# A change to a kernel

A Trainium2 kernel in raw Bass. Each change is traced through the code before it is run; then its result is given, and at the end why.

## The inputs

From the reference program:

~~~python
kernel_name = 'mk_xattn_ffn_d4_seqx_r4_3cb82f'
~~~

The reference program's inputs, by name, type and shape:

~~~text
x: float32 [8, 256, 256]
ctx_1024: float32 [8, 256, 256]
mask_BxSxS2_ik1: int32 [8, 256, 256]
L0_xattn_Wq: float32 [256, 256]
L0_xattn_bq: float32 [256]
L0_xattn_Wk: float32 [256, 256]
L0_xattn_bk: float32 [256]
L0_xattn_Wv: float32 [256, 256]
L0_xattn_bv: float32 [256]
L0_xattn_Wo: float32 [256, 256]
L0_xattn_bo: float32 [256]
L0_ffn_W1: float32 [1024, 256]
L0_ffn_b1: float32 [1024]
L0_ffn_W2: float32 [256, 1024]
L0_ffn_b2: float32 [256]
L1_xattn_ln_g: float32 [256]
L1_xattn_ln_b: float32 [256]
L1_xattn_Wq: float32 [256, 1024]
L1_xattn_Wkv: float32 [256, 2048]
L1_xattn_Wm: float32 [256, 1024]
L1_xattn_Wo: float32 [1024, 256]
L1_xattn_bo: float32 [256]
L1_ffn_gate_w1: float32 [256, 256]
L1_ffn_gate_b1: float32 [256]
L1_ffn_gate_w2: float32 [8, 256]
L1_ffn_gate_b2: float32 [8]
L1_ffn_W1: float32 [1024, 256]
L1_ffn_b1: float32 [1024]
L1_ffn_W2: float32 [256, 1024]
L1_ffn_b2: float32 [256]
L1_ffn_TW1: float32 [8, 1024, 256]
L1_ffn_Tb1: float32 [8, 1024]
L1_ffn_TW2: float32 [8, 256, 1024]
L1_ffn_Tb2: float32 [8, 256]
L2_xattn_Wq: float32 [256, 256]
L2_xattn_bq: float32 [256]
L2_xattn_Wk: float32 [256, 256]
L2_xattn_bk: float32 [256]
L2_xattn_Wv: float32 [256, 256]
L2_xattn_bv: float32 [256]
L2_xattn_Wg: float32 [256, 256]
L2_xattn_bg: float32 [256]
L2_xattn_Wo: float32 [256, 256]
L2_xattn_bo: float32 [256]
L2_ffn_sg: float32 [704, 256]
L2_ffn_su: float32 [704, 256]
L2_ffn_sd: float32 [256, 704]
L2_ffn_rg: float32 [7, 704, 256]
L2_ffn_ru: float32 [7, 704, 256]
L2_ffn_rd: float32 [7, 256, 704]
L2_ffn_wr: float32 [7, 256]
L2_ffn_rb: float32 [7]
L3_xattn_w_cq: float32 [256]
L3_xattn_b_cq: float32 []
L3_xattn_w_c: float32 [256]
L3_xattn_b_c: float32 []
L3_xattn_w_q: float32 [256]
L3_xattn_b_q: float32 []
L3_xattn_W_l: float32 [256, 1024]
L3_xattn_b_l: float32 [256]
L3_ffn_norm_weight: float32 [256]
L3_ffn_gate_w: float32 [8, 256]
L3_ffn_w1: float32 [8, 512, 256]
L3_ffn_b1: float32 [8, 512]
L3_ffn_w2: float32 [8, 256, 512]
L3_ffn_b2: float32 [8, 256]
~~~

## The kernel

This version passes the check below. Parts that the changes do not touch are left out, as marked.

~~~python
from contextlib import ExitStack
import concourse.bass as bass
from concourse import mybir
F32 = mybir.dt.float32
F32R = mybir.dt.float32r
BF16 = mybir.dt.bfloat16
I32 = mybir.dt.int32
U32 = mybir.dt.uint32
ALU = mybir.AluOpType
ACT = mybir.ActivationFunctionType
AX = mybir.AxisListType
P = 128
B, S, D = 8, 256, 256
TOK = B * S
NT = TOK // P
TPB = S // P
GROUP = NT // 2
KD = D // P
# ... lines 19 to 27 left out
NE = 8
# ... lines 29 to 42 left out
def semaphores(nc, ctx, stage, names):
    names = names.split()
    free = sorted(nc.free_semaphores)
    first = next(n for n in free if all(n + i in free for i in range(len(names))))
    sems = [nc.alloc_semaphore(f"{stage}_{n}", first + i) for i, n in enumerate(names)]
    def end():
        nc.all_engine_barrier(sems_to_clear=range(first, first + len(sems)))
        for s in sems:
            nc.release_semaphore(s)
    ctx.callback(end)
    return sems
def x_tile(sh, t):
    return sh.X[:, bass.ds(t * D, D)]
def x_batch(sh, b):
    return sh.X[:, bass.ds(b * TPB * D, TPB * D)]
def tiles(ap, n=TPB):
    return ap.rearrange("p (t d) -> p t d", t=n)
def over_tiles(ap, n=TPB):
    return ap.unsqueeze(1).to_broadcast([P, n, ap.shape[1]])
def layernorm_vector(dve, sh, src, dst, stats, stats_ready, rstd_ready, normed, b, eps=LN_EPS, per=1, k=0, n=TPB):
    layernorm_statistics(dve, sh, src, stats, stats_ready, b, eps, per, k, n)
    layernorm_apply(dve, sh, src, dst, rstd_ready, normed, b, per, k, n)
def layernorm_statistics(dve, sh, src, stats, stats_ready, b, eps=LN_EPS, per=1, k=0, n=TPB):
    for t in range(n):
        ins = dve.bn_stats(sh.bn6[:, t, :], src(t))
    ins.then_inc(stats, 1)
    dve.wait_ge(stats, b * (3 * per) + 3 * k + 1)
    dve.sem_inc(stats, 1)
    for t in range(n):
        ins = dve.bn_aggr(sh.mv[:, t, :], sh.bn6[:, t, :])
# ... lines 73 to 75 left out
def layernorm_apply(dve, sh, src, dst, rstd_ready, normed, b, per=1, k=0, n=TPB):
    dve.wait_ge(rstd_ready, b * per + k + 1)
    for t in range(n):
        ins = dve.tensor_scalar(dst[:, t, :], src(t), sh.mv[:, t, 0:1], sh.rstd[:, t:t + 1], ALU.subtract, ALU.mult)
    ins.then_inc(normed, 1)
def layernorm_pool(pool, sh, stats_ready, rstd_ready, k, n=TPB):
    pool.wait_ge(stats_ready, k + 1)
    pool.tensor_tensor(sh.rstd[:, 0:n], sh.var[:, 0:n], sh.minus_half[:, 0:n], ALU.pow).then_inc(rstd_ready, 1)
def transpose_batch(pe, sh, out, src, n_rows=TPB, n_cols=KD):
# ... lines 85 to 88 left out
def product(pe, out, lhsT, rhs):
    n = len(lhsT)
    for k in range(n):
        ins = pe.matmul(out, lhsT[k], rhs[k], start=(k == 0), stop=(k == n - 1))
    return ins
# ... lines 94 to 98 left out
        ins = pe.matmul(out, lhsT[k][1], rhs[k][0], start=False, stop=(k == n - 1))
    return ins
def stage_start(nc, sh, d):
    with ExitStack() as ctx:
        zeroed, made = semaphores(nc, ctx, "st", "zeroed made")
        block = ctx.enter_context(nc.Block())
        @block.gpsimd
        def _(pool):
            pool.memset(sh.ident[:], 0.0).then_inc(zeroed, 1)
            pool.wait_ge(zeroed, 1)
            pool.affine_select(out=sh.ident[:], in_=sh.ident[:], compare_op=ALU.not_equal, fill=1.0, base=0,
# ... lines 110 to 114 left out
            pool.tensor_copy(sh.ident16[:], sh.ident[:]).then_inc(made, 1)
            pool.wait_ge(made, 5)
def layer0_ffn(nc, sh, ctx):
    def sb(name, shape, dt=F32):
        return ctx.enter_context(nc.sbuf_tensor("b_" + name, shape, dt))
    ff = Shared()
    ff.w, ff.wq = sb("w", [P, 2, KD * F0]), sb("wq", [P, 2, KD * F0], BF16)
# ... lines 122 to 134 stand in the diff
        sp.dma_start(dst, d[name]).then_inc(ff.w_loaded, 16)
def ffn_sum_weights(dve, ff, k):
    dve.wait_ge(ff.w_loaded, 4 * 16)
# ... lines 138 to 141 left out
def ffn_scale_weights(dve, sh, ff):
    dve.wait_ge(ff.total_ps, 1)
    dve.tensor_scalar(ff.wscale[:], sh.bank[0][:, 0:2], 1.0 / (D * F0), QEPS, ALU.mult, ALU.max).then_inc(ff.chain, 1)
    dve.wait_ge(ff.chain, 2)
    dve.reciprocal(ff.winv[:], ff.wscale[:]).then_inc(ff.chain, 1)
    dve.wait_ge(ff.chain, 3)
    for k in range(2):
        dve.tensor_scalar(ff.w[:, k], ff.w[:, k], ff.winv[:, k:k + 1], ROUND, ALU.mult, ALU.add).then_inc(ff.chain, 1)
def ffn_ternary(dve, ff, k, bounded, ready):
    dve.wait_ge(ff.chain, 5)
    dve.tensor_scalar(ff.w[:, k], ff.w[:, k], ROUND, 1.0, ALU.subtract, ALU.min).then_inc(bounded, 1)
    dve.wait_ge(bounded, 1)
    dve.tensor_scalar(ff.wq[:, k], ff.w[:, k], -1.0, None, ALU.max).then_inc(ready, 1)
def ffn_quantize(dve, wscale, b, x, absmax, inv, scale, k, rounded, steps, ready):
    dve.tensor_reduce(absmax[:], x[:], AX.X, ALU.max, apply_absolute_value=True).then_inc(steps, 1)
    dve.wait_ge(steps, b * 4 + 1)
    dve.tensor_scalar(absmax[:], absmax[:], QEPS, None, ALU.max).then_inc(steps, 1)
    dve.wait_ge(steps, b * 4 + 2)
    dve.tensor_scalar(scale[:], absmax[:], wscale[:, k:k + 1], 1.0 / QB, ALU.mult, ALU.mult)
    dve.reciprocal(inv[:], absmax[:]).then_inc(steps, 1)
    dve.wait_ge(steps, b * 4 + 3)
    dve.tensor_scalar(inv[:], inv[:], QB, None, ALU.mult).then_inc(steps, 1)
    dve.wait_ge(steps, b * 4 + 4)
    for t in range(TPB):
        dve.tensor_scalar(rounded[:, t], x[:, t], inv[:, t:t + 1], ROUND, ALU.mult, ALU.add).then_inc(ready, 1)
def ffn_statistics(dve, sh, ff, b):
    layernorm_statistics(dve, sh, lambda t: x_tile(sh, b * TPB + t), ff.stats, ff.stats_ready, b)
# ... lines 169 to 175 stand in the diff
    pool.tensor_scalar(rounded[:, t], rounded[:, t], ROUND + QB, ROUND - QB - 1.0, ALU.min, ALU.max).then_inc(ready, 1)
def ffn_take_in(pool, sh, ff, b):
    layernorm_pool(pool, sh, ff.stats_ready, ff.rstd_ready, b)
    for t in range(TPB):
        ffn_clamp(pool, ff, b, ff.xr, t, ff.xr_rounded, ff.xr_ready)
def ffn_integers(act, ff, b, rounded, q, rounded_ready, ready):
    for t in range(TPB):
        act.wait_ge(rounded_ready, b * TPB + t + 1)
        act.activation(q[:, t], rounded[:, t], ACT.Identity, bias=ff.unround[:, 0:1]).then_inc(ready, 1)
def stage_l0(nc, sh, d):
    with ExitStack() as ctx:
        ff = layer0_ffn(nc, sh, ctx)
        l0_attention(nc, sh, d, ff)
        l0_ffn(nc, sh, d, ff)
def l0_attention(nc, sh, d, ff):
    with ExitStack() as ctx:
        def sb(name, shape, dt=F32):
            return ctx.enter_context(nc.sbuf_tensor("a_" + name, shape, dt))
# ... lines 194 to 202 left out
        mask, lowered = sb("mask", [P, TPB, S], I32), sb("lowered", [P, 2, TPB * S])
        xn, xnT = sb("xn", [P, TPB, D]), sb("xnT", [P, 2, KD, S], F32R)
# ... lines 205 to 211 left out
        (kq_loaded, wv_loaded, wo_loaded, w_high, w_ready, bias_ready, v_cleared, first_x_loaded, x_loaded, ctx_loaded, mask_loaded, lowered_ready,
         ctx_high, ctx_ready, stats, stats_ready, rstd_ready, xn_ready, job_ps, job_high, q_bias_ready, job_ready, v_high, v_ready,
         s_ps, s_read, max_ready, exp_ready, rsums_ready, probs_ready, probsT_ps, probsT_high, probsT_ready, values_ps, att_ready,
         bo_added, x_done) = semaphores(
# ... lines 216 to 219 left out
        bank, psum = sh.bank, sh.psum
# ... lines 221 to 226 left out
        SLOTS = {0: ("turn", 0), 1: ("out", 0), 2: ("v", 0), 3: ("kq", 0), 4: ("kq", 1), 6: ("kq", 2), 7: ("kq", 3)}
# ... lines 228 to 493 left out
        def _(pe):
# ... lines 495 to 539 left out
            def turn(U):
# ... lines 541 to 569 left out
            for U in range(UNITS + 1):
                if U < UNITS:
                    turn(U)
# ... lines 573 to 582 left out
def l0_ffn(nc, sh, d, ff):
    with ExitStack() as ctx:
        def sb(name, shape, dt=F32):
            return ctx.enter_context(nc.sbuf_tensor("b_" + name, shape, dt))
        KF = F0 // P
        wq, wscale, b1, b2 = ff.wq, ff.wscale, ff.b1, ff.b2
# ... lines 589 to 680 stand in the diff
                    for c in range(KD):
                        at = (t * KD + c) * P
# ... lines 683 to 695 stand in the diff
                        ins = pe.transpose(hqT_p[t][:].bitcast(BF16)[:, c * P:(c + 1) * P], hq[:, t, c * P:(c + 1) * P], sh.ident16[:])
                    ins.then_inc(ff.hqT_ps, 1)
                pe.wait_ge(ff.out_read, b)
                for t in range(TPB):
                    pe.wait_ge(ff.hqT_ready, b * TPB + t + 1)
# ... lines 701 to 716 stand in the diff
            return ctx.enter_context(nc.sbuf_tensor("c_" + name, shape, dt))
        SK = 2 * S
        KC = SK // P
        HR = H // 2
        MR = HR * DH1 // P
# ... lines 722 to 726 left out
        w_stage = sb("w_stage", [P, 2, 4, KD, P])
        w_split = sb("w_split", [P, 2, 4, KD, MR * P], F32R)
# ... lines 729 to 731 left out
        x1, xn = sb("x1", [P, TPB, D]), sb("xn", [P, TPB, D])
# ... lines 733 to 739 left out
        w_loaded = semaphores(nc, ctx, "c", "w_loaded0 w_loaded1")
        (s_loaded, w_high, w_ready, ctx_loaded, ctx_high, ctx_ready, x_high, x_ready, stats, stats_ready,
         rstd_ready, xn_ready, xnT_ready, job_ps, job_high, job_ready, mem_ready, first_turned, s_ps, max_ready, exp_ready, rsums_ready, probs_ready,
         probsT_ps, probsT_high, probsT_ready, values_ps, other_ready, att_ready, x_done) = semaphores(
            nc, ctx, "c", "s_loaded w_high w_ready ctx_loaded ctx_high ctx_ready x_high x_ready stats stats_ready "
            "rstd_ready xn_ready xnT_ready job_ps job_high job_ready mem_ready first_turned s_ps max_ready exp_ready rsums_ready probs_ready "
            "probsT_ps probsT_high probsT_ready values_ps other_ready att_ready x_done")
        bank, psum = sh.bank, sh.psum
# ... lines 748 to 751 left out
        SLOTS = {(0, 1): ("v", 2), (1, 0): ("v", 3), (1, 1): ("kx", 0), (2, 1): ("q", 0), (3, 0): ("km", 0), (3, 1): ("out", 0),
# ... lines 753 to 756 left out
        def plan(kind, n, r, where, slot=None):
# ... lines 758 to 869 left out
        def _(dve):
# ... lines 871 to 886 left out
            def add_out(n):
                _, t, r, where, _, _ = jobs[n]
                b, half = r % B, r // B
                ps = bank[where][:, 0:D]
                if turn_of(n) is not None:
                    dve.wait_ge(xnT_ready, KD * turn_of(n) + t + 1)
                if r < 0:
                    dve.wait_ge(job_ready, n)
                    dve.sem_inc(job_ready, 1)
                    return
                dve.wait_ge(job_ps, n + 1)
                xt = x_tile(sh, b * TPB + t)
                if half == 0:
                    dve.tensor_tensor(xt, xt, ps, ALU.add).then_inc(job_ready, 1)
                    dve.wait_ge(job_ready, n + 1)
                    dve.tensor_tensor(xt, xt, bo[:], ALU.add).then_inc(x_done, 1)
                else:
                    dve.wait_ge(x_done, b * TPB + t + 1)
                    dve.tensor_tensor(xt, xt, ps, ALU.add).then_inc(job_ready, 1)
# ... lines 906 to 1079 left out
        def _(pe):
# ... lines 1081 to 1144 left out
            def turn(U):
# ... lines 1146 to 1189 left out
def stage_l1_ffn(nc, sh, d):
    with ExitStack() as ctx:
        def sb(name, shape, dt=F32):
            return ctx.enter_context(nc.sbuf_tensor("d_" + name, shape, dt))
# ... lines 1194 to 1209 left out
        xn = m1[:, 0, 0:2].rearrange("p a (b d) -> p (a b) d", d=D)
# ... lines 1211 to 1222 left out
        bank = sh.bank
# ... lines 1224 to 1382 left out
def stage_l2_attention(nc, sh, d):
    with ExitStack() as ctx:
        def sb(name, shape, dt=F32):
            return ctx.enter_context(nc.sbuf_tensor("e_" + name, shape, dt))
# ... lines 1387 to 1389 left out
        xn = sb("xn", [P, 2 * TPB, D])
        v, probs, xo = [sb(n, [P, 2, TPB, D]) for n in ("v", "probs", "xo")]
        ctxT, xnT, qT, kT, gate, probsT, att = [sb(n, [P, 2, KD, S]) for n in ("ctxT", "xnT", "qT", "kT", "gate", "probsT", "att")]
        negmax, sums, rsums = sb("negmax", [P, 2, TPB]), sb("sums", [P, 2, TPB]), sb("rsums", [P, 2, TPB])
        w_loaded, bias_ready, stats, stats_ready, rstd_ready, xn_ready = semaphores(
# ... lines 1395 to 1402 left out
        g_p, s_p, probsT_p, att_p, out_p = xnT_p, k_p, v_p, q_p, xnT_p
# ... lines 1404 to 1502 left out
        def _(pe):
# ... lines 1504 to 1521 left out
            def do_pair(i, last):
# ... lines 1523 to 1550 left out
                for a in range(2):
# ... lines 1552 to 1555 left out
                    ins.then_inc(out_ps[a], 1)
# ... lines 1557 to 1563 left out
def experts(nc, sh, d, tag, layer, width, gated):
    with ExitStack() as ctx:
        def sb(name, shape, dt=F32):
            return ctx.enter_context(nc.sbuf_tensor(f"{tag}_{name}", shape, dt))
        NR = E2 if gated else E3
        OWN, LAST = (7, 9) if gated else (0, 0)
        TILES = (2 * TOK + NR * (P - 1)) // P
        ALL = OWN + TILES + LAST
        SLOTS = 2 if gated else 4
        SEQ = NR + (2 if gated else 0)
        XB, YB = 4, 4
        NC = -(-width // P)
        NIN = 2 if gated else 1
        WIN, WCOLS = NIN * KD * width, NIN * KD * width + NC * D
        PER = NIN * width
        HW = NC * P
        w_stage = sb("w_stage", [P, WCOLS])
        w_split = sb("w_split", [P, SLOTS, 2, WCOLS], F32R)
        wr, small = sb("wr", [P, KD, NE]), sb("small", [P, NE])
        if not gated:
            nw, b2, wtsT = sb("nw", [P, KD]), sb("b2", [NE, D]), sb("wtsT", [NE, TOK])
            ms, rms = sb("ms", [P, GROUP]), sb("rms", [P, GROUP])
            b1, b1_rows = sb("b1", [P, NE, NC]), sb("b1_rows", [P, NE, NC * P])
            square = b1_rows[:, 0:NE // 2].rearrange("p e (t d) -> p (e t) d", d=D)
            wt1, wt2, wts = sb("wt1", [P, NT, NE]), sb("wt2", [P, NT, NE]), sb("wts", [P, NT, NE])
        iota_i, iota, iota_t = sb("iota_i", [P, TILES], I32), sb("iota", [P, NE]), sb("iota_t", [P, TILES])
        tri, same, mask = sb("tri", [P, P]), sb("same", [P, NE]), sb("mask", [P, P + NE])
        upto = sb("upto", [P, NE, NE])
        xn = sb("xn", [P, NT, D])
        xnT = sb("xnT", [P, 2, KD, TOK], F32R)
        wr_split = sb("wr_split", [P, KD, 2, NE], F32R)
        logits, top, topi, topf = sb("logits", [P, NT, NE]), sb("top", [P, NT, 8]), sb("topi", [P, NT, 8], U32), sb("topf", [P, NT, 8])
        dl, rw1, rw2 = sb("dl", [P, NT]), sb("rw1", [P, NT]), sb("rw2", [P, NT])
# ... lines 1597 to 1602 stand in the diff
        xs, xT = sb("xs", [P, XB, D]), sb("xT", [P, 2, 2, D], F32R)
        act_out, h = sb("act_out", [P, 2, 832 if gated else HW]), sb("h", [P, 2, HW])
        hT = sb("hT", [P, 2, 2, HW], F32R)
        y = sb("y", [P, YB, D])
        spare = w_stage[:, 0:NT * D] if gated else b1_rows[:].rearrange("p e w -> p (e w)")
# ... lines 1608 to 1619 stand in the diff
        scattered, gathered = sh.scattered[layer], sh.gathered[layer]
        bank = sh.bank
        turned_p, y_p = bank[5], [bank[6], bank[7]]
        route_p = bank[5]
        SMALL = [(wr, layer + "_wr"), (small, layer + "_small")] + ([] if gated else [(nw, layer + "_nw"), (b2, layer + "_b2")])
        n_small = len(SMALL) + (0 if gated else 1)
        N_IN = 3 if gated else 1
        COMBINE_AT = {ALL - 4: 0, ALL - 3: 1, ALL - 2: 2}
        HT_PARTS = 2 if gated else 1
        def routed(n):
            return OWN <= n < OWN + TILES
        def own_tile(n):
            return n if n < OWN else n - TILES
# ... lines 1633 to 1636 left out
        def _(sp):
            def load_weights(s):
                if s:
                    sp.wait_ge(w_ready, s)
                at = (s - 1) % NE if gated else s
                sp.dma_start(w_stage[:], d[layer + "_w"][:, at, 0:WCOLS]).then_inc(w_loaded, 16)
            for dst, name in SMALL:
                sp.dma_start(dst[:], d[name]).then_inc(s_loaded, 16)
            if not gated:
                sp.dma_start(b1[:], d[layer + "_w"][:, :, WCOLS:WCOLS + NC]).then_inc(s_loaded, 16)
# ... lines 1647 to 1651 left out
            for s in range(2, SEQ):
                load_weights(s)
        @block.gpsimd
        def _(pool):
# ... lines 1656 to 1658 left out
            for g in range(NT // GROUP):
                layernorm_pool(pool, sh, stats_ready, rstd_ready, g, n=GROUP)
                if not gated:
                    pool.wait_ge(ms_ready, g + 1)
# ... lines 1663 to 1678 stand in the diff
                split(1)
            pool.wait_ge(sh.zeroed, 16)
            pool.wait_ge(route_ready, 1)
            for t in range(NT):
                for k in range(2):
                    pool.indirect_dma_start(out=sh.x_sorted[:, :], out_offset=bass.IndirectOffsetOnAxis(ap=dest[:, k, t:t + 1], axis=0),
                                            in_=xn[:, t], in_offset=None).then_inc(scattered, 16)
            pool.wait_ge(table_ready, 1)
            for s in range(1 if gated else 2, SEQ):
                split(s)
            pool.wait_ge(w_ready, SEQ)
            for i in range(YB):
                pool.wait_ge(y_stored[i], 16 * len(range(i, TILES, YB)))
            for t in range(NT):
                for k, into in enumerate((xn, y_second)):
# ... lines 1694 to 1697 left out
        def _(dve):
            def statistics(g):
                layernorm_statistics(dve, sh, lambda t: x_tile(sh, g * GROUP + t), stats, stats_ready, g, n=GROUP)
# ... lines 1701 to 1705 left out
            def normalize():
                statistics(0)
                for g in range(NT // GROUP):
# ... lines 1709 to 1723 left out
                    if g == 0:
                        dve.wait_ge(s_loaded, 16 * n_small)
                        dve.tensor_copy(wr_split[:, :, 0], wr[:]).then_inc(wr_high, 1)
                        dve.wait_ge(wr_high, 1)
                        dve.tensor_tensor(wr_split[:, :, 1], wr[:], wr_split[:, :, 0].bitcast(F32), ALU.subtract).then_inc(wr_ready, 1)
# ... lines 1729 to 1748 left out
            def choose():
# ... lines 1750 to 1759 left out
                dve.tensor_tensor(dl[:], top[:, :, 1], top[:, :, 0], ALU.subtract).then_inc(top_ready, 1)
# ... lines 1761 to 1772 left out
            def route():
# ... lines 1774 to 1778 left out
                link(dve.tensor_scalar(n_tiles[:], n_tiles[:], ROUND, 1.0, ALU.subtract, ALU.max))
                link(dve.tensor_tensor(before[:], upto[:], n_tiles[:].unsqueeze(1).to_broadcast([P, NE, NE]), ALU.mult))
                link(dve.tensor_reduce(ends_f[:], before[:], AX.X, ALU.add))
                link(dve.tensor_tensor(starts[:], ends_f[:], n_tiles[:], ALU.subtract))
                link(dve.scalar_tensor_tensor(pos[:], starts[:].unsqueeze(1).to_broadcast([P, NT, NE]), float(P), rank, ALU.mult, ALU.add))
                dve.tensor_tensor(picked[:, 0], first[:], pos[:], ALU.mult)
                link(dve.tensor_tensor(picked[:, 1], second[:], pos[:], ALU.mult))
# ... lines 1786 to 1791 stand in the diff
                dve.tensor_copy(tile_e[:], tile_e_f[:]).then_inc(table_ready, 1)
            def biases():
                dve.tensor_tensor(wt1[:], first[:], over_e(rw1[:].unsqueeze(2)), ALU.mult)
                link(dve.tensor_tensor(wt2[:], second[:], over_e(rw2[:].unsqueeze(2)), ALU.mult))
                dve.tensor_tensor(wts[:], wt1[:], wt2[:], ALU.add).then_inc(wts_ready, 1)
                for n in range(NT // 4):
                    dve.wait_ge(wtsT_ps, n + 1)
                    dve.tensor_copy(wtsT[:, n * 512:(n + 1) * 512], bank[n % 2][0:NE, :]).then_inc(wtsT_ready, 1)
                for n in range(NT // 2):
                    dve.wait_ge(bias_ps, n + 1)
                    dve.tensor_tensor(sh.X[:, n * 512:(n + 1) * 512], sh.X[:, n * 512:(n + 1) * 512], bank[2 + n % 4][:], ALU.add)\
                       .then_inc(bias_read, 1)
            def low_xT(n):
                r = n - OWN
                dve.wait_ge(xT_high, r + 1)
                if gated:
                    dve.tensor_tensor(xT[:, r % 2, 1], turned_p[:, 0:D], xT[:, r % 2, 0].bitcast(F32), ALU.subtract).then_inc(xT_ready, 1)
                else:
                    for c in range(KD):
                        ins = dve.scalar_tensor_tensor(xT[:, r % 2, 1, c * P:(c + 1) * P], turned_p[:, c * P:(c + 1) * P], nw[:, c:c + 1],
                                                       xT[:, r % 2, 0, c * P:(c + 1) * P].bitcast(F32), ALU.mult, ALU.subtract)
                    ins.then_inc(xT_ready, 1)
            def gate(n):
                k = n % 2
                dve.wait_ge(in_ps, n * N_IN + 2)
# ... lines 1817 to 1823 left out
            def add_b1(n):
                k = n % 2
                dve.wait_ge(in_ps, n + 1)
                e = dve.value_load(tile_e[0:1, n:n + 1], min_val=0, max_val=NR - 1)
                dve.tensor_tensor(act_out[:, k], bank[k][:], b1_rows[:, bass.ds(e, 1), :].rearrange("p e w -> p (e w)"), ALU.add)\
                   .then_inc(act_ready, 1)
            def low_hT(n):
# ... lines 1831 to 1833 left out
                dve.tensor_tensor(hT[:, k, 1, 0:512], ps[0][:], hT[:, k, 0, 0:512].bitcast(F32), ALU.subtract).then_inc(hT_ready, 1)
# ... lines 1835 to 1839 left out
            def take_y(n):
                dve.wait_ge(down_ps, n + 1)
                if not routed(n):
                    xt = x_tile(sh, own_tile(n))
                    dve.tensor_tensor(xt, y_p[n % 2][:, 0:D], xt, ALU.add).then_inc(y_ready, 1)
# ... lines 1845 to 1888 left out
        def _(act):
            def high_xT(n):
# ... lines 1891 to 1894 left out
                else:
                    for c in range(KD):
                        ins = act.activation(xT[:, r % 2, 0, c * P:(c + 1) * P], turned_p[:, c * P:(c + 1) * P], ACT.Copy,
                                             scale=nw[:, c:c + 1])
# ... lines 1899 to 1911 left out
            def high_hT(n):
                k = n % 2
                for i, ps in enumerate(hT_p(n)):
                    act.wait_ge(hT_ps, n * HT_PARTS + i + 1)
                    w = 256 if i else 512
                    act.activation(hT[:, k, 0, i * 512:i * 512 + w], ps[:, 0:w], ACT.Copy).then_inc(hT_high, 1)
            def keep_y(n):
# ... lines 1919 to 1921 left out
                act.activation(y[:, n % YB], y_p[n % 2][:, 0:D], ACT.Copy).then_inc(y_ready, 1)
# ... lines 1923 to 1927 left out
            for g in range(NT // GROUP):
# ... lines 1929 to 1933 left out
                for c in range(KD):
                    for n in range(2):
                        act.wait_ge(xnT_ps, (g * KD + c) * 2 + n + 1)
                        at = (g * 2 + n) * 512
                        act.activation(xnT[:, 0, c, at:at + 512], bank[2 * c + n][:], ACT.Copy,
                                       scale=1.0 if gated else nw[:, c:c + 1]).then_inc(xnT_high, 1)
            act.wait_ge(top_ready, 1)
            act.activation(rw2[:], dl[:], ACT.Exp).then_inc(exp_ready, 1)
            for n in range(-3, ALL):
                if routed(n + 3):
# ... lines 1944 to 1948 left out
                if routed(n - 1):
# ... lines 1950 to 1955 left out
        def _(pe):
            def turn_x(n):
                r = n - OWN
# ... lines 1959 to 1961 left out
                else:
                    pe.wait_ge(table_ready, 1)
# ... lines 1964 to 1970 stand in the diff
                w = w_split[:, bass.ds(slot[n], 1), hl, cols].rearrange("p o c -> p (o c)") if routed(n) else w_split[:, 0, hl, cols]
                return w.rearrange("p (j m c) -> p j m c", m=2, c=P)[:, :, part] if gated and part < 2 else w
            def w_out(n, c, hl):
                cols = slice(WIN + c * D, WIN + (c + 1) * D)
                return w_split[:, bass.ds(slot[n], 1), hl, cols].rearrange("p o c -> p (o c)") if routed(n) else w_split[:, 0, hl, cols]
# ... lines 1976 to 1990 stand in the diff
                    if gated:
                        if n and part != 1:
# ... lines 1993 to 1998 left out
                    product_split(pe, out, x, [[w_in(n, c, hl, part) for hl in range(2)] for c in range(KD)]).then_inc(in_ps, 1)
            def turn_h(n):
# ... lines 2001 to 2004 left out
                for i, ps in enumerate(hT_p(n)):
                    for c in range(4 * i, min(NC, 4 * i + 4)):
                        ins = pe.transpose(ps[:, (c - 4 * i) * P:(c - 4 * i + 1) * P], h[:, n % 2, c * P:(c + 1) * P], sh.ident[:])
# ... lines 2008 to 2013 stand in the diff
                for c in range(NC):
                    high = hT[:, n % 2, 0, c * P:(c + 1) * P]
# ... lines 2016 to 2042 left out
            pe.wait_ge(wr_ready, 1)
# ... lines 2044 to 2052 left out
            else:
                ranks()
                for e in range(NE):
                    if e >= 4:
                        pe.wait_ge(b1_ready, e - 3)
                    for c in range(NC):
                        ins = pe.transpose(bank[e % 4][:, c * P:(c + 1) * P], b1[:, e, c:c + 1].to_broadcast([P, P]), sh.ident[:])
                    ins.then_inc(b1_ps, 1)
                pe.wait_ge(b1_ready, NE)
                pe.wait_ge(wts_ready, 1)
                for n in range(NT // 4):
                    if n >= 2:
                        pe.wait_ge(wtsT_ready, n - 1)
# ... lines 2066 to 2087 left out
def layer3_routing(nc, sh, ctx):
    def sb(name, shape, dt=F32):
        return ctx.enter_context(nc.sbuf_tensor("h_" + name, shape, dt))
    ro = Shared()
    ro.w_stage, ro.w_split = sb("w_stage", [P, W3]), sb("w_split", [P, SLOTS3, 2, W3], F32R)
# ... lines 2093 to 2097 left out
    ro.xt, ro.xtT = sb("xt", [P, 2, PAIR, D]), sb("xtT", [P, KD, PAIR * P])
# ... lines 2099 to 2135 left out
        ins = dve.bn_stats(ro.bn6[:, t, :], x_tile(sh, i * PAIR + t))
# ... lines 2137 to 2139 left out
        ins = dve.bn_aggr(ro.mv[:, t, :], ro.bn6[:, t, :])
# ... lines 2141 to 2154 left out
        ins = dve.tensor_scalar(ro.xt[:, i % 2, t], x_tile(sh, i * PAIR + t), ro.mv[:, t, 0:1], ro.rstd[:, PAIR + t:PAIR + t + 1],
                                ALU.subtract, ALU.mult)
# ... lines 2157 to 2175 left out
        ins = act.activation(x, x, ACT.Identity, bias=ro.shift[:, t:t + 1], scale=ro.grow[:, t:t + 1])
# ... lines 2177 to 2180 left out
        ins = product(pe, out[:, t * NE:(t + 1) * NE], [ro.xtT[:, c, t * P:(t + 1) * P] for c in range(KD)],
                      [ro.wr[:, c] for c in range(KD)])
# ... lines 2183 to 2187 left out
        ins = dve.max(ro.top[:, i * PAIR + t], out[:, t * NE:(t + 1) * NE])
    step(ins)
    for t in range(PAIR):
        ins = dve.max_index(ro.topi[:, i * PAIR + t], ro.top[:, i * PAIR + t], out[:, t * NE:(t + 1) * NE])
# ... lines 2192 to 2225 left out
def l3_attention(nc, sh, d, ro, steps):
    with ExitStack() as ctx:
        def sb(name, shape, dt=F32):
            return ctx.enter_context(nc.sbuf_tensor("g_" + name, shape, dt))
# ... lines 2230 to 2232 left out
        xn = sb("xn", [P, 2 * TPB, D])
        cx, probs, xo = [sb(n, [P, 2, TPB, D]) for n in ("cx", "probs", "xo")]
# ... lines 2235 to 2237 left out
        w_loaded, bias_ready, stats, stats_ready, rstd_ready, xn_ready = semaphores(
# ... lines 2239 to 2247 left out
        out_p = [(s_p[a][:, 0:D], probsT_p[a][:, 0:D]) for a in range(2)]
# ... lines 2249 to 2466 left out
def l3_experts(nc, sh, d, ro, steps):
    with ExitStack() as ctx:
        def sb(name, shape, dt=F32):
            return ctx.enter_context(nc.sbuf_tensor("h_" + name, shape, dt))
        TILES = TILES3
        NC, WIN = F3 // P, KD * F3
        LAST = B // 2 - 1
        dl, rw1, rw2 = sb("dl", [P, NT]), sb("rw1", [P, NT]), sb("rw2", [P, NT])
        totals, pos = sb("totals", [P, P]), sb("pos", [P, NT, NE])
        n_tiles, before, ends, ends_f = sb("n_tiles", [P, NE]), sb("before", [P, NE, NE]), sb("ends", [P, NE], I32), sb("ends_f", [P, NE])
        starts, picked = sb("starts", [P, NE]), sb("picked", [P, 2, NT, NE])
        passed, tile_e_f, tile_e = sb("passed", [P, TILES, E3 - 1]), sb("tile_e_f", [P, TILES]), sb("tile_e", [P, TILES], I32)
# ... lines 2479 to 2490 left out
        bank = sh.bank
# ... lines 2492 to 2494 left out
        slot = {}
# ... lines 2496 to 2532 left out
        def _(dve):
# ... lines 2534 to 2591 left out
            def add_b1(n):
                dve.wait_ge(ro.in_ps, n + 1)
                slot[n] = dve.value_load(tile_e[0:1, n:n + 1], min_val=0, max_val=E3 - 1)
                dve.tensor_tensor(act_out[:, n % 2], in_p[n % 2][:], ro.b1_rows[:, bass.ds(slot[n], 1), :].rearrange("p e w -> p (e w)"),
                                  ALU.add).then_inc(ro.act_ready, 1)
# ... lines 2597 to 2658 left out
        def _(pe):
# ... lines 2660 to 2685 left out
            expert = {}
# ... lines 2687 to 2724 left out
def program(nc, d, out, n_stages=99):
    with ExitStack() as ctx:
        def sb(name, shape, dt=F32):
            return ctx.enter_context(nc.sbuf_tensor(name, shape, dt))
        sh = Shared()
        sh.X = sb("X", [P, NT * D])
        sh.ident, sh.ident16 = sb("ident", [P, P]), sb("ident16", [P, P], BF16)
        sh.ones, sh.minus_half = sb("ones", [P, P]), sb("minus_half", [P, GROUP])
        sh.bn6, sh.mv = sb("bn6", [P, GROUP, 6]), sb("mv", [P, GROUP, 2])
        sh.var, sh.rstd = sb("var", [P, GROUP]), sb("rstd", [P, GROUP])
        sh.psum = ctx.enter_context(nc.psum_tensor("bank", [P, 8, 512], F32))
        sh.bank = [sh.psum[:, i] for i in range(8)]
        sh.zero = sb("zero", [P, D])
        sh.zeroed = ctx.enter_context(nc.semaphore("zeroed"))
        sh.scattered = {n: ctx.enter_context(nc.semaphore(f"{n}_scattered")) for n in ("L2", "L3")}
        sh.gathered = {n: [ctx.enter_context(nc.semaphore(f"{n}_gathered{q}")) for q in range(k)] for n, k in (("L2", GQ), ("L3", 8))}
        sh.x_sorted = nc.dram_tensor("x_sorted", (TILES2 * P, D), F32).ap()
        sh.y_sorted = nc.dram_tensor("y_sorted", (TILES2 * P, D), F32).ap()
        sh.x_rows = nc.dram_tensor("x_rows", (TOK, D), F32).ap()
        sh.y_rows = nc.dram_tensor("y_rows", (2 * TOK + TILES3 * P, D), F32).ap()
        sh.b1_rows = nc.dram_tensor("b1_rows", (E3, F3), F32).ap()
        sh.out = out
# ... lines 2747 to 2749 left out
def laid_out(inputs):
# ... lines 2751 to 2806 left out
    def expert(w_in, w_out, tail=()):
# ... lines 2808 to 2835 left out
~~~

## The check

Each version is built for the chip and then run in the instruction-level simulator with its race detector on. The run must end, and the outputs must be finite and agree with the reference within bounds. A version can fail by a data race, a semaphore race, a deadlock, NaN or inf, wrong values, a read of memory that it has not written, or a refusal by the build. The simulator fills memory that was never written with NaN and refuses most reads of bytes that still belong to an earlier tile.

## Change 1, to the kernel above

~~~diff
--- before.py
+++ after.py
@@ -122,13 +122,14 @@
     ff.wsum, ff.wscale, ff.winv = sb("wsum", [P, 2]), sb("wscale", [P, 2]), sb("winv", [P, 2])
     ff.b1, ff.b2, ff.unround = sb("b1", [P, F0]), sb("b2", [P, D]), sb("unround", [P, 1])
     ff.xn, ff.xr, ff.xq, ff.xqT = sb("xn", [P, TPB, D]), sb("xr", [P, TPB, D]), sb("xq", [P, TPB, D], BF16), sb("xqT", [P, TPB, D], BF16)
-    ff.xa, ff.xinv, ff.xscale = sb("xa", [P, TPB]), sb("xinv", [P, TPB]), sb("xscale", [P, TPB])
+    ff.xa, ff.xinv, ff.xscale, ff.back = sb("xa", [P, TPB]), sb("xinv", [P, TPB]), sb("xscale", [P, 2, TPB]), sb("back", [P, TPB])
     (ff.w_loaded, ff.chain, ff.sum_ready, ff.total_ps, ff.w1_bounded, ff.w1_ready, ff.w2_bounded, ff.w2_ready, ff.stats, ff.stats_ready, ff.rstd_ready, ff.xn_ready, ff.x_chain,
-     ff.xr_ready, ff.xq_ready, ff.xqT_ps, ff.xqT_ready, ff.h_ps, ff.h_scaled, ff.gelu_done, ff.h_chain, ff.hr_ready, ff.hq_ready,
-     ff.hqT_ps, ff.hqT_ready, ff.out_ps, ff.out_read, ff.x_done, ff.xr_rounded, ff.hr_rounded, ff.turn) = semaphores(
+     ff.xr_ready, ff.xq_ready, ff.xqT_ps, ff.xqT_ready, ff.h_ps, ff.gelu_done, ff.h_chain, ff.hr_ready, ff.hq_ready,
+     ff.hqT_ps, ff.hqT_ready, ff.out_ps, ff.out_read, ff.x_done, ff.xr_rounded, ff.hr_rounded, ff.turn,
+     ff.back_ready, ff.diag_ready, ff.added) = semaphores(
         nc, ctx, "b", "w_loaded chain sum_ready total_ps w1_bounded w1_ready w2_bounded w2_ready stats stats_ready rstd_ready xn_ready x_chain "
-        "xr_ready xq_ready xqT_ps xqT_ready h_ps h_scaled gelu_done h_chain hr_ready hq_ready hqT_ps hqT_ready out_ps "
-        "out_read x_done xr_rounded hr_rounded turn")
+        "xr_ready xq_ready xqT_ps xqT_ready h_ps gelu_done h_chain hr_ready hq_ready hqT_ps hqT_ready out_ps "
+        "out_read x_done xr_rounded hr_rounded turn back_ready diag_ready added")
     return ff
 def ffn_load_weights(sp, ff, d):
     for dst, name in [(ff.w[:, 0], "L0_w1"), (ff.w[:, 1], "L0_w2"), (ff.b1[:], "L0_b1"), (ff.b2[:], "L0_b2")]:
@@ -169,7 +170,11 @@
 def ffn_quantize_x(dve, sh, ff, b):
     layernorm_apply(dve, sh, lambda t: x_tile(sh, b * TPB + t), ff.xn, ff.rstd_ready, ff.xn_ready, b)
     dve.wait_ge(ff.xn_ready, b + 1)
-    ffn_quantize(dve, ff.wscale, b, ff.xn, ff.xa, ff.xinv, ff.xscale, 0, ff.xr, ff.x_chain, ff.xr_rounded)
+    if b:
+        dve.wait_ge(ff.xq_ready, b * TPB)
+    ffn_quantize(dve, ff.wscale, b, ff.xn, ff.xa, ff.xinv, ff.xscale[:, b % 2], 0, ff.xr, ff.x_chain, ff.xr_rounded)
+    dve.wait_ge(ff.diag_ready, TPB * b)
+    dve.tensor_scalar(ff.back[:], ff.xinv[:], ff.winv[:, 0:1], None, ALU.mult).then_inc(ff.back_ready, 1)
 def ffn_clamp(pool, ff, b, rounded, t, rounded_ready, ready):
     pool.wait_ge(rounded_ready, b * TPB + t + 1)
     pool.sem_inc(ff.turn, 1)
@@ -589,92 +594,93 @@
         xr, xq, xqT, xscale = ff.xr, ff.xq, ff.xqT, ff.xscale
         h, hr, hq = sb("h", [P, TPB, F0]), sb("hr", [P, TPB, F0]), sb("hq", [P, TPB, F0], BF16)
         hqT = sb("hqT", [P, TPB, F0], BF16)
-        ha, hinv, hscale = sb("ha", [P, TPB]), sb("hinv", [P, TPB]), sb("hscale", [P, TPB])
-        xo = sb("xo", [P, TPB, D])
+        ha, hinv, hscale = sb("ha", [P, TPB]), sb("hinv", [P, TPB]), sb("hscale", [P, 2, TPB])
+        diag = sb("diag", [P, TPB, P])
         bank = sh.bank
-        xqT_p, h_p = bank[0], [[bank[1], bank[2]], [bank[3], bank[4]]]
+        xqT_p, h_p = bank[0], [sh.psum[:, 1:3], sh.psum[:, 3:5]]
         hqT_p, out_p = [bank[5], bank[6]], bank[7]
         w1q = wq[:, 0].rearrange("p (c f) -> p c f", c=KD)
         w2q = wq[:, 1].rearrange("p (c f) -> p c f", c=KF)
         block = ctx.enter_context(nc.Block())
         @block.gpsimd
         def _(pool):
-            def batch(b, ahead):
+            def add_bias(b):
+                pool.tensor_tensor(tiles(x_batch(sh, b)), tiles(x_batch(sh, b)), over_tiles(b2[:]), ALU.add).then_inc(ff.x_done, 1)
+            add_bias(0)
+            ffn_take_in(pool, sh, ff, 1)
+            add_bias(1)
+            for b in range(B):
                 for t in range(TPB):
                     ffn_clamp(pool, ff, b, hr, t, ff.hr_rounded, ff.hr_ready)
-                if ahead >= 2:
+                if b + 2 < B:
                     ffn_take_in(pool, sh, ff, b + 2)
-                pool.wait_ge(ff.out_read, b + 1)
-                pool.sem_inc(ff.turn, 1)
-                pool.tensor_tensor(x_batch(sh, b), x_batch(sh, b), xo[:].rearrange("p t d -> p (t d)"), ALU.add).then_inc(ff.x_done, 1)
-            ffn_take_in(pool, sh, ff, 1)
-            with pool.Fori(0, B - 2) as b:
-                batch(b, ahead=2)
-            batch(B - 2, ahead=1)
-            batch(B - 1, ahead=0)
+                    add_bias(b + 2)
         @block.vector
         def _(dve):
-            def keep_xqT(b):
-                dve.wait_ge(ff.xqT_ps, b + 1)
-                dve.tensor_copy(xqT[:].rearrange("p t d -> p (t d)"), xqT_p[:].bitcast(BF16)[:, 0:TPB * D]).then_inc(ff.xqT_ready, 1)
-            def scale_hidden(b):
-                for t in range(TPB):
-                    dve.wait_ge(ff.h_ps, b * TPB + t + 1)
-                    for n in range(2):
-                        ins = dve.scalar_tensor_tensor(h[:, t, n * 512:(n + 1) * 512], h_p[t][n][:], xscale[:, t:t + 1],
-                                                       b1[:, n * 512:(n + 1) * 512], ALU.mult, ALU.add)
-                    ins.then_inc(ff.h_scaled, 1)
-            def batch(b, ahead):
-                dve.wait_ge(ff.gelu_done, b * TPB + TPB)
-                ffn_quantize(dve, wscale, b, h, ha, hinv, hscale, 1, hr, ff.h_chain, ff.hr_rounded)
-                if ahead >= 1:
-                    dve.wait_ge(ff.hr_rounded, b * TPB + TPB)
-                    scale_hidden(b + 1)
-                if ahead >= 2:
-                    ffn_statistics(dve, sh, ff, b + 2)
-                    ffn_quantize_x(dve, sh, ff, b + 2)
+            def add_out(b):
                 dve.wait_ge(ff.out_ps, b + 1)
                 dve.wait_ge(ff.x_done, b + 1)
                 for t in range(TPB):
-                    ins = dve.scalar_tensor_tensor(xo[:, t], out_p[:, t * D:(t + 1) * D], hscale[:, t:t + 1], b2[:], ALU.mult, ALU.add)
+                    xt = x_tile(sh, b * TPB + t)
+                    ins = dve.scalar_tensor_tensor(xt, out_p[:, t * D:(t + 1) * D], hscale[:, b % 2, t:t + 1], xt, ALU.mult, ALU.add)
                 ins.then_inc(ff.out_read, 1)
-                if ahead >= 2:
-                    keep_xqT(b + 2)
-            dve.sem_inc(ff.x_done, 1)
-            keep_xqT(0)
             ffn_ternary(dve, ff, 1, ff.w2_bounded, ff.w2_ready)
-            scale_hidden(0)
             ffn_statistics(dve, sh, ff, 1)
             ffn_quantize_x(dve, sh, ff, 1)
-            keep_xqT(1)
-            with dve.Fori(0, B - 2) as b:
-                batch(b, ahead=2)
-            batch(B - 2, ahead=1)
-            batch(B - 1, ahead=0)
-            dve.wait_ge(ff.x_done, B + 1)
+            for b in range(B):
+                dve.wait_ge(ff.gelu_done, b * TPB + TPB)
+                ffn_quantize(dve, wscale, b, h, ha, hinv, hscale[:, b % 2], 1, hr, ff.h_chain, ff.hr_rounded)
+                if b + 2 < B:
+                    ffn_statistics(dve, sh, ff, b + 2)
+                if b:
+                    add_out(b - 1)
+                if b + 2 < B:
+                    ffn_quantize_x(dve, sh, ff, b + 2)
+            add_out(B - 1)
+            dve.wait_ge(ff.out_read, B)
         @block.scalar
         def _(act):
+            def lay_diagonal(b):
+                act.wait_ge(ff.back_ready, b + 1)
+                act.wait_ge(ff.h_ps, b * TPB)
+                for t in range(TPB):
+                    act.activation(diag[:, t], sh.ident[:], ACT.Copy, scale=ff.back[:, t:t + 1]).then_inc(ff.diag_ready, 1)
+            def keep_xqT(b):
+                act.wait_ge(ff.xqT_ps, b + 1)
+                act.activation(xqT[:].rearrange("p t d -> p (t d)"), xqT_p[:].bitcast(BF16)[:, 0:TPB * D], ACT.Copy).then_inc(ff.xqT_ready, 1)
             def gelu(b):
                 for t in range(TPB):
-                    act.wait_ge(ff.h_scaled, b * TPB + t + 1)
-                    act.activation(h[:, t], h[:, t], ACT.Gelu).then_inc(ff.gelu_done, 1)
-            def batch(b, ahead):
+                    act.wait_ge(ff.h_ps, b * TPB + t + 1)
+                    if b:
+                        act.wait_ge(ff.hr_rounded, (b - 1) * TPB + t + 1)
+                    act.activation(h[:, t], h_p[t].rearrange("p a f -> p (a f)"), ACT.Gelu, scale=xscale[:, b % 2, t:t + 1])\
+                       .then_inc(ff.gelu_done, 1)
+            lay_diagonal(0)
+            keep_xqT(0)
+            gelu(0)
+            lay_diagonal(1)
+            ffn_integers(act, ff, 1, xr, xq, ff.xr_ready, ff.xq_ready)
+            keep_xqT(1)
+            for b in range(B):
                 ffn_integers(act, ff, b, hr, hq, ff.hr_ready, ff.hq_ready)
+                if b + 1 < B:
+                    gelu(b + 1)
                 for t in range(TPB):
                     act.wait_ge(ff.hqT_ps, b * TPB + t + 1)
                     act.activation(hqT[:, t], hqT_p[t][:].bitcast(BF16), ACT.Copy).then_inc(ff.hqT_ready, 1)
-                if ahead >= 1:
-                    gelu(b + 1)
-                if ahead >= 2:
+                if b + 2 < B:
+                    lay_diagonal(b + 2)
                     ffn_integers(act, ff, b + 2, xr, xq, ff.xr_ready, ff.xq_ready)
-            gelu(0)
-            ffn_integers(act, ff, 1, xr, xq, ff.xr_ready, ff.xq_ready)
-            with act.Fori(0, B - 2) as b:
-                batch(b, ahead=2)
-            batch(B - 2, ahead=1)
-            batch(B - 1, ahead=0)
+                    keep_xqT(b + 2)
         @block.tensor
         def _(pe):
+            def add_b1(b):
+                for t in range(TPB):
+                    pe.wait_ge(ff.diag_ready, b * TPB + t + 1)
+                    if b:
+                        pe.wait_ge(ff.gelu_done, (b - 1) * TPB + t + 1)
+                    for n in range(2):
+                        pe.matmul(h_p[t][:, n], diag[:, t], b1[:, n * 512:(n + 1) * 512], start=True, stop=False)
             def take_in(b):
                 pe.wait_ge(ff.xq_ready, b * TPB + TPB)
                 for t in range(TPB):
@@ -683,13 +689,18 @@
                         ins = pe.transpose(xqT_p[:].bitcast(BF16)[:, at:at + P], xq[:, t, c * P:(c + 1) * P], sh.ident16[:])
                 ins.then_inc(ff.xqT_ps, 1)
                 pe.wait_ge(ff.xqT_ready, b + 1)
-                pe.wait_ge(ff.h_scaled, b * TPB)
                 for t in range(TPB):
                     for n in range(2):
-                        ins = product(pe, h_p[t][n][:], [xqT[:, t, c * P:(c + 1) * P] for c in range(KD)],
-                                      [w1q[:, c, n * 512:(n + 1) * 512] for c in range(KD)])
+                        for c in range(KD):
+                            ins = pe.matmul(h_p[t][:, n], xqT[:, t, c * P:(c + 1) * P], w1q[:, c, n * 512:(n + 1) * 512],
+                                            start=False, stop=(c == KD - 1))
                     ins.then_inc(ff.h_ps, 1)
-            def batch(b, ahead):
+            pe.wait_ge(ff.w1_ready, 1)
+            for b in range(2):
+                add_b1(b)
+                take_in(b)
+            pe.wait_ge(ff.w2_ready, 1)
+            for b in range(B):
                 for t in range(TPB):
                     pe.wait_ge(ff.hq_ready, b * TPB + t + 1)
                     for c in range(KF):
@@ -701,16 +712,9 @@
                     ins = product(pe, out_p[:, t * D:(t + 1) * D], [hqT[:, t, c * P:(c + 1) * P] for c in range(KF)],
                                   [w2q[:, c] for c in range(KF)])
                 ins.then_inc(ff.out_ps, 1)
-                if ahead >= 2:
+                if b + 2 < B:
+                    add_b1(b + 2)
                     take_in(b + 2)
-            pe.wait_ge(ff.w1_ready, 1)
-            take_in(0)
-            take_in(1)
-            pe.wait_ge(ff.w2_ready, 1)
-            with pe.Fori(0, B - 2) as b:
-                batch(b, ahead=2)
-            batch(B - 2, ahead=1)
-            batch(B - 1, ahead=0)
 def stage_l1_attention(nc, sh, d):
     with ExitStack() as ctx:
         def sb(name, shape, dt=F32):
@@ -1597,6 +1601,7 @@
         first, second, chosen = sb("first", [P, NT, NE]), sb("second", [P, NT, NE]), sb("chosen", [P, NT, NE])
         totals, pos = sb("totals", [P, P]), sb("pos", [P, NT, NE])
         n_tiles, before, ends, ends_f = sb("n_tiles", [P, NE]), sb("before", [P, NE, NE]), sb("ends", [P, NE], I32), sb("ends_f", [P, NE])
+        in_ends = sb("in_ends", [P, NE], I32)
         starts, picked = sb("starts", [P, NE]), sb("picked", [P, 2, NT, NE])
         passed, tile_e_f, tile_e = sb("passed", [P, TILES, NR - 1]), sb("tile_e_f", [P, TILES]), sb("tile_e", [P, TILES], I32)
         dest_f, dest = sb("dest_f", [P, 2, NT]), sb("dest", [P, 2, NT], I32)
@@ -1608,12 +1613,12 @@
         y_second = spare.rearrange("p (t d) -> p t d", d=D)
         (s_loaded, stats, stats_ready, rstd_ready, xn_ready, ms_ready, rms_ready, t_ready, xnT_ps, xnT_high, xnT_kept, logits_ps,
          iota_ready, tri_ready, step, top_ready, exp_ready, chosen_ready, totals_ps, totals_ready, rank_ps, table_ready, route_ready,
-         wts_ready, wtsT_ps, wtsT_ready, bias_ps, bias_read, b1_ps, b1_ready, w_loaded, w_taken, w_high, w_ready, wr_high, wr_ready,
+         wts_ready, wtsT_ps, wtsT_ready, bias_ps, bias_read, b1_ps, b1_ready, w_loaded, w_taken, w_high, w_in_ready, w_ready, wr_high, wr_ready,
          turned_ps, xT_high, xT_ready, in_ps, act_ready, h_ready, hT_ps, hT_high, hT_ready, down_ps, y_ready, summed,
          *slots) = semaphores(
             nc, ctx, tag, "s_loaded stats stats_ready rstd_ready xn_ready ms_ready rms_ready t_ready xnT_ps xnT_high xnT_kept "
             "logits_ps iota_ready tri_ready step top_ready exp_ready chosen_ready totals_ps totals_ready rank_ps table_ready "
-            "route_ready wts_ready wtsT_ps wtsT_ready bias_ps bias_read b1_ps b1_ready w_loaded w_taken w_high w_ready wr_high wr_ready "
+            "route_ready wts_ready wtsT_ps wtsT_ready bias_ps bias_read b1_ps b1_ready w_loaded w_taken w_high w_in_ready w_ready wr_high wr_ready "
             "turned_ps xT_high xT_ready in_ps act_ready h_ready hT_ps hT_high hT_ready down_ps y_ready summed "
             + " ".join([f"xs_loaded{i}" for i in range(XB)] + [f"y_stored{i}" for i in range(YB)]))
         xs_loaded, y_stored = slots[:XB], slots[XB:]
@@ -1663,16 +1668,25 @@
                     pool.tensor_tensor(rms[:], ms[:], sh.minus_half[:], ALU.pow).then_inc(rms_ready, 1)
             def split(s):
                 pool.wait_ge(w_loaded, 16 * s + 16)
-                if gated and s == SLOTS:
+                k, e = s % SLOTS, s - SLOTS - 1
+                if s == SLOTS:
+                    pool.wait_ge(in_ps, N_IN * OWN)
+                elif s > SLOTS:
+                    pool.wait_ge(in_ps, pool.value_load(in_ends[0:1, e:e + 1], min_val=N_IN * (OWN + 1), max_val=N_IN * (OWN + TILES)))
+                pool.sem_inc(w_taken, 1)
+                pool.tensor_copy(w_split[:, k, 0, 0:WIN], w_stage[:, 0:WIN]).then_inc(w_high, 1)
+                pool.wait_ge(w_high, 2 * s + 1)
+                pool.tensor_tensor(w_split[:, k, 1, 0:WIN], w_stage[:, 0:WIN], w_split[:, k, 0, 0:WIN].bitcast(F32), ALU.subtract)\
+                    .then_inc(w_in_ready, 1)
+                if s == SLOTS:
                     pool.wait_ge(down_ps, OWN)
-                elif s >= SLOTS:
-                    e = s - SLOTS - (1 if gated else 0)
+                elif s > SLOTS:
                     pool.wait_ge(down_ps, pool.value_load(ends[0:1, e:e + 1], min_val=OWN + 1, max_val=OWN + TILES))
                 pool.sem_inc(w_taken, 1)
-                k = s % SLOTS
-                pool.tensor_copy(w_split[:, k, 0], w_stage[:]).then_inc(w_high, 1)
-                pool.wait_ge(w_high, s + 1)
-                pool.tensor_tensor(w_split[:, k, 1], w_stage[:], w_split[:, k, 0].bitcast(F32), ALU.subtract).then_inc(w_ready, 1)
+                pool.tensor_copy(w_split[:, k, 0, WIN:WCOLS], w_stage[:, WIN:WCOLS]).then_inc(w_high, 1)
+                pool.wait_ge(w_high, 2 * s + 2)
+                pool.tensor_tensor(w_split[:, k, 1, WIN:WCOLS], w_stage[:, WIN:WCOLS], w_split[:, k, 0, WIN:WCOLS].bitcast(F32),
+                                   ALU.subtract).then_inc(w_ready, 1)
             pool.wait_ge(xn_ready, NT // GROUP)
             split(0)
             if not gated:
@@ -1786,6 +1800,7 @@
                 link(dve.tensor_reduce(dest_f[:], picked[:], AX.X, ALU.add))
                 dve.tensor_copy(dest[:], dest_f[:]).then_inc(route_ready, 1)
                 dve.tensor_scalar(ends[:], ends_f[:], float(OWN), None, ALU.add)
+                dve.tensor_scalar(in_ends[:], ends_f[:], float(N_IN), float(N_IN * OWN), ALU.mult, ALU.add)
                 link(dve.tensor_tensor(passed[:], iota_t[:].unsqueeze(2).to_broadcast([P, TILES, NR - 1]),
                                        ends_f[:, 0:NR - 1].unsqueeze(1).to_broadcast([P, TILES, NR - 1]), ALU.is_ge))
                 link(dve.tensor_reduce(tile_e_f[:], passed[:], AX.X, ALU.add))
@@ -1964,7 +1979,7 @@
                 for c in range(KD):
                     ins = pe.transpose(turned_p[:, c * P:(c + 1) * P], xs[:, r % XB, c * P:(c + 1) * P], sh.ident[:])
                 ins.then_inc(turned_ps, 1)
-            slot = {}
+            slot, expert = {}, {}
             def w_in(n, k, hl, part):
                 at = k * PER
                 cols = slice(at, at + 512) if not gated else slice(at, at + 1024) if part < 2 else slice(at + 1024, at + PER)
@@ -1976,15 +1991,15 @@
             def project_in(n):
                 if routed(n):
                     r = n - OWN
-                    e = pe.value_load(tile_e[0:1, r:r + 1], min_val=0, max_val=NR - 1)
+                    e = expert[n] = pe.value_load(tile_e[0:1, r:r + 1], min_val=0, max_val=NR - 1)
                     s = e + (1 if gated else 0)
                     slot[n] = s % SLOTS
-                    pe.wait_ge(w_ready, s + 1)
+                    pe.wait_ge(w_in_ready, s + 1)
                     pe.wait_ge(xT_ready, r + 1)
                     x = [[xT[:, r % 2, hl, c * P:(c + 1) * P] for hl in range(2)] for c in range(KD)]
                 else:
                     if n in (0, OWN + TILES):
-                        pe.wait_ge(w_ready, 1 if n == 0 else SEQ)
+                        pe.wait_ge(w_in_ready, 1 if n == 0 else SEQ)
                     t = own_tile(n)
                     x = [[xnT[:, hl, c, t * P:(t + 1) * P] for hl in range(2)] for c in range(KD)]
                 for part in range(N_IN):
@@ -2008,6 +2023,10 @@
                     ins.then_inc(hT_ps, 1)
             def project_out(n):
                 pe.wait_ge(hT_ready, HT_PARTS * (n + 1))
+                if routed(n):
+                    pe.wait_ge(w_ready, expert[n] + 2)
+                elif n in (0, OWN + TILES):
+                    pe.wait_ge(w_ready, 1 if n == 0 else SEQ)
                 if n >= 2:
                     pe.wait_ge(y_ready, n - 1)
                 out = y_p[n % 2][:, 0:D]
~~~

### Trace

1. The diff, hunk by hunk.
 - layer0_ffn: `xscale` becomes `[P, 2, TPB]`, `ff.back` is new, `h_scaled` goes, `back_ready diag_ready added` come.
 - ffn_quantize_x: adds a wait on `xq_ready`, a wait on `diag_ready`, and the write of `back`.
 - l0_ffn: `xo` goes, `diag` comes, `hscale` gets two halves, banks 1-4 become two pairs; the loops of pool, vector, scalar and tensor are unrolled and rewritten.
 - experts: `in_ends` and `w_in_ready` are new; `split` works in two column ranges; `project_in` waits on `w_in_ready`, `project_out` on `w_ready`.

2. Names. The tuple ends `ff.turn, ff.back_ready, ff.diag_ready, ff.added`, and the string ends `turn back_ready diag_ready added`; `h_scaled` is gone from the same place in both. `w_in_ready` stands between `w_high` and `w_ready` in both lists. `added` is never used, which is harmless. Space: `xo` frees 2048 bytes a partition, `diag` takes 1024, the rest is tens of bytes.

3. The arithmetic. `xscale` is absmax·wscale/127 (for QB = 127), and `back` is `xinv` (QB/absmax) times `winv` (1/wscale), so `back` is 1/xscale. The diag matmul puts b1/xscale in PSUM, the integer products add to it, and Gelu with `scale=xscale` returns xscale·ints + b1. `b1` was formerly an elementwise operand of shape `[P, F0]`, so row p holds what row p needs. Only fp32 rounding changes.

4. PSUM flags. Does `start=True` of one output clear another group? `h_p[t][:, n]` is bank 1+2t+n in full, so the four groups have four banks. The Trainium skill's PSUM page says first_mm clears the bits of the whole bank and later matmuls accumulate where the bit is set. Every product has `start=False` and follows add_b1 on the same queue, where matmuls complete in program order. The groups are right.

5. Operands. ACT reads `[P, 1024]` over two banks, under its 4K PSUM limit. `ACT.Copy` with a pointer scale already occurs with `nw`. DVE add_out has one PSUM input and one SBUF input. Pool's `add_bias` touches SBUF only. All are legal.

6. First trips. DVE's batch 0 of `ffn_quantize_x` lies in attention lines left out; the removed code likewise began l0_ffn with batch 0 quantized. With it, back_ready = 1. ACT lay_diagonal(0): diag_ready 1, 2. PE add_b1(0), transposes, xqT_ps = 1; ACT keep_xqT(0); PE products, h_ps 1, 2; ACT gelu(0), gelu_done 1, 2. ACT lay_diagonal(1) waits back_ready 2 and h_ps 2, so PE has finished reading `diag` and `xqT`. DVE quantize_x(1) waits xq_ready 2 and diag_ready 2, both reached without it. PE add_b1(1) waits diag_ready 3, 4 and gelu_done 1, 2. No cycle.

7. A middle trip, b = 3. DVE waits gelu_done 8, quantizes h into `hr`, then takes statistics(5). add_out(2) needs out_ps 3: PE's trip 2 needs hqT(2), which ACT copies after gelu(3), already done. quantize_x(5) needs rstd_ready 6 (pool take_in(5), after the clamps of hr(3)), xq_ready 10 and diag_ready 10 (ACT at the end of trip 2, from back_ready 5 of DVE's trip 2). ACT's keep_xqT(4) needs xqT_ps 5 from PE trip 2, whose product waited out_read 2 from DVE's trip 2. Nothing waits on its own successor. Last trip: add_out(7) waits out_ps 8 and x_done 8; pool makes exactly 8 add_bias increments, and the removed `dve.sem_inc(ff.x_done, 1)` matches the lower count.

8. Overwrites with h_scaled gone.
 - `h`: gelu(b) waits `hr_rounded` (b-1)·2+t+1, after DVE's last read of that tile.
 - `hr`: DVE writes batch b after gelu_done 2b+2; ACT ran ffn_integers(b-1) before gelu(b) on a strict FIFO.
 - `xscale` half b%2: rewritten in DVE trip b after gelu_done 2b+2, the last reader of batch b.
 - `hscale`: add_out(b-1) reads the half that trip b does not write.
 - `xr`: the wait on `xq_ready` b·TPB. `back`: the wait on `diag_ready` TPB·b.
 - Banks 1-4: add_b1(b) waits gelu_done of b-1 per tile. Bank 0: PE passed `xqT_ready` b. Bank 7: `out_read`.
 - `xq`: ACT integers(b+2) follow keep_xqT(b+1), which waited for the transposes.

9. X. Could add_bias(b) change X under the layernorm? It follows ffn_take_in(b), whose clamps wait for both roundings of b; DVE had waited `xn_ready` before those. add_bias(0) comes after attention's closing barrier, with batch 0 quantized. DVE add_out(b) waits x_done b+1. Ordered.

10. experts. The call lines are left out; `expert[n] + 2` and `e = s - SLOTS - 1` fit only gated, where s = e+1. Ungated, the last expert would wait for NR+1 of NR increments. Layer 3 has its own `l3_experts`, so a gated-only use is what the printed lines suggest.

11. Gated counts: N_IN = 3, OWN = 7, SLOTS = 2. split(2) rewrites slot 0 after in_ps 21 and, for the out columns, down_ps 7. split(s > 2) uses index s-3, the expert that held the slot; `in_ends` = 3·`ends_f` + 21 equals in_ps after its last tile. `in_ends` is written before `table_ready`, which pool waits for before split(2). w_high rises twice a split: 2s+1, 2s+2 match. `w_taken` now rises twice; no printed line waits on it.

12. Does splitting the wait expose half-written weights? `w_in` columns end at KD·PER = WIN, guarded by w_in_ready s+1; `w_out` starts at WIN, guarded by w_ready e+2 = s+1. w_stage is refilled after w_ready s, raised by the second subtraction; the first subtraction, which also reads w_stage, was issued earlier on pool. Each Q7 core starts its share of N+1 after its share of N, and completion needs all cores, so the increment covers both.

13. Could split block PE? project_in of expert e's first tile n needs split(e) finished, hence down_ps of expert e-3, whose last tile is at most n-3 since every expert has at least one tile. The old code needed expert e-2, so the demand is looser. project_out(n) needs expert e-2 done, earlier still.

14. Weighing. No certain fault was found. The riskiest new access is ACT's rewrite of the single `diag` buffer, closed by `act.wait_ge(ff.h_ps, b * TPB)`; next is the early rewrite of in-columns, closed by the `in_ends` wait. What remains is the unseen calls of experts and of batch 0. The forecast is a pass.

Verdict before the run: it passes the check (chance of passing: 83 in 100).

### Result

The version passed the check. It also gave the right result on a Trainium2 chip.

## Why change 1 passed

A near version failed with a data race:

~~~text
RaceCondition: Single-core race (core 0)
WRITE(b_xr) without proper synchronization with prior op READ(b_xr) which is Activation instruction #406, but this WRITE is only synchronized with Activation instructions through #403.
Prior Instruction I-5576 : ACT Activation wait:S[b_xr_ready]>=3 out=[dt.bfloat16@b_xq_set:[[512, 128], [1, 256]]] in=[dt.float32@b_xr_set:[[512, 128], [1, 256]], dt.float32@b_unround_set:[[1, 128], [1, 1]], 1, 0] func=ActivationFunctionType.Identity  update:S[b_xq_ready]++1
[cut]
~~~

From that version to this one:

~~~diff
--- before.py
+++ after.py
@@ -171,4 +171,6 @@
     layernorm_apply(dve, sh, lambda t: x_tile(sh, b * TPB + t), ff.xn, ff.rstd_ready, ff.xn_ready, b)
     dve.wait_ge(ff.xn_ready, b + 1)
+    if b:
+        dve.wait_ge(ff.xq_ready, b * TPB)
     ffn_quantize(dve, ff.wscale, b, ff.xn, ff.xa, ff.xinv, ff.xscale[:, b % 2], 0, ff.xr, ff.x_chain, ff.xr_rounded)
     dve.wait_ge(ff.diag_ready, TPB * b)
~~~

The message puts the break at `xr`. In the starting kernel DVE ran `keep_xqT(1)` before it quantized batch 2. Its wait on `xqT_ps` 2 followed PE's wait on `xq_ready` 4, so DVE knew that ACT had read `xr`. The change moves `keep_xqT` to ACT, and DVE loses that route. The added `dve.wait_ge(ff.xq_ready, b * TPB)` replaces it: for b = 2 it waits for 4, both tiles of batch 1.

The near version lacks only this wait and its `if b:`. The ACT read in its message waits `b_xr_ready` >= 3, which is b = 1, t = 0 of `ffn_integers(act, ff, 1, xr, xq, ...)`. The writer is not named; likely it is DVE's `rounded` write for batch 2. By then DVE had waited for `gelu_done` 2, which covers ACT through `gelu(0)`. Then come two diagonal copies and the read, which fits #403 against #406. The `diag_ready` wait comes after that write and cannot help.

The deciding rule is the message's: the write must be synchronized with the prior read. The code shows which wait supplies that.

The trace in hindsight. The forecast was right. Step 8 decided it: "`xr`: the wait on `xq_ready` b·TPB" names the line whose removal gave the race. It did not list the route that DVE lost with `keep_xqT`, and step 14 ranked `diag` and the in-columns as riskier. Steps 6, 9 and 10 rest on left-out lines, for batch 0, the attention's end and the calls of `experts`; the value of `QB` in step 3 is assumed. The pass settles for this run that batch 0 is ready in time, and the unprinted calls did not cause a failure; the chip also gave the right result.

To carry over. When a copy moves from one engine to another, list what its waits told the old engine about other buffers, and check that each later overwrite on that engine still follows a wait that covers the last reader.
